# A change to a kernel

A Trainium2 kernel in raw Bass. Each change is traced through the code before it is run; then its result is given, and at the end why.

## The inputs

From the reference program:

~~~python
kernel_name = 'mk_conv_preact_d2_conv_nchw192_r2_d7508c'
~~~

The reference program's inputs, by name, type and shape:

~~~text
x: float32 [8, 96, 48, 48]
L0_conv_in_proj_w: float32 [384, 96]
L0_conv_conv_w: float32 [192, 1, 3, 3]
L0_conv_conv_b: float32 [192]
L0_conv_x_proj_w: float32 [4, 44, 192]
L0_conv_dt_w: float32 [4, 192, 12]
L0_conv_dt_b: float32 [4, 192]
L0_conv_A_logs: float32 [768, 16]
L0_conv_Ds: float32 [768]
L0_conv_ln_w: float32 [192]
L0_conv_ln_b: float32 [192]
L0_conv_out_proj_w: float32 [96, 192]
L1_conv_w_qkv: float32 [288, 96]
L1_conv_w_dw: float32 [288, 1, 3, 3]
L1_conv_w_proj: float32 [96, 96]
~~~

## The kernel

This version passes the check below. Parts that the changes do not touch are left out, as marked.

~~~python
from contextlib import ExitStack
import numpy as np
import concourse.bass as bass
from concourse import mybir
F32 = mybir.dt.float32
BF16 = mybir.dt.bfloat16
ALU = mybir.AluOpType
ACT = mybir.ActivationFunctionType
C, H, W = 96, 48, 48
L = H * W
HL = L // 2
DI, DA, DB = 192, 128, 64
K, N, R = 4, 16, 12
PC = 384
NPC = L // PC
SC = 2 * PC
NG = DI // 32
TG = 4
SPT = L // SC
SPG = TG * SPT
DSTEPS = NG * SPG
BODY = 2 * SPG
NS = NG // 2
NT = NG * TG
YP = L // 16
HEADS, HD = 8, 12
HG = 4
MB = L // 128
TERMS = 9
KEY_DMAS = 3
KS_ORDER = (0, 2, 1, 3)
NORMS = 4
DT_ROWS = {0: 0, 2: 32, 1: 64, 3: 96}
BC_ROWS = {1: 0, 3: 32, 0: 64, 2: 96}
SCALE = float(HD) ** -0.5
NEAR_1 = 2.0 ** -round(np.log2(L))
GN_EPS, LN_EPS, NORM_EPS = 1e-5, 1e-5, 1e-12
PADW = W + 2
PADL = (H + 2) * PADW
PAD2 = (H // 2 + 2) * PADW
RD, LEAD = 6, 5
LN_EXP_TABLES = "natural_log_exp_and_others"
DVE_CHAIN = 35
PIECES = MB * HG
PER_STEP = PIECES // BODY
STRETCHES = K * NS
FRONT = K * NS - NS
CHUNKS = NPC
XC = PC + 2 * W
FRONT_UNITS = tuple((3 + 3 * (c - 2) + i, c, part) for c in range(2, NPC) for i, part in enumerate(("gelu", "out")))
FRONT_SUMS = (4, 7, 10, 13)
PAD10 = 10 * PADW
COPY_O, DEN_MM, DEN_LN, DEN_EXP, DIVIDE, PROJ_MM, PROJ_EV, RESIDUAL = 1, 3, 3, 4, 5, 8, 8, 16
JOBS = 3
LOAD_JOB = (0, 5, 11)
JOB_START = (4, 9, 15)
ACT_STAGES = {"abs": 0, "relu": 0, "exp": 1, "ln": 1}
POOL_STAGES = {"add": 3, "times_u": 4, "u0": 5, "u_rest": 6, "u1": 7, "u2": 8}
ACT_JOBS = sorted((JOB_START[j] + t, j, i, n) for j in range(JOBS) for i, (n, t) in enumerate(ACT_STAGES.items()))
POOL_JOBS = sorted((JOB_START[j] + t, j, i, n) for j in range(JOBS) for i, (n, t) in enumerate(POOL_STAGES.items()))
NA, NP = len(ACT_JOBS), len(POOL_JOBS)
def place(jobs, j, name):
    return 1 + next(i for i, x in enumerate(jobs) if x[1] == j and x[3] == name)
LATE = 6
def step_scores(t, late=False):
    if late:
        return range(4 * max(t - LATE, 0), 4 * max(t + 1 - LATE, 0))
    return range(PER_STEP * t, PER_STEP * (t + 1))
# ... lines 69 to 81 left out
    before = {x: order[i - ring] if i >= ring else None for i, x in enumerate(order)}
    return slots, before, order
RING = 7
SCAN_RING = 2
class Chain:
    def __init__(self, engine, sem, b, count):
        self.engine, self.sem, self.base, self.count, self.n = engine, sem, b * count, count, 0
    def mark(self, ins):
        ins.then_inc(self.sem, 1)
        self.n += 1
        return self.n
    def wait(self, n=None):
        self.engine.wait_ge(self.sem, self.base + (self.n if n is None else n))
    def link(self, ins):
        self.mark(ins)
        self.wait()
    def end(self):
        assert self.n == self.count, (self.n, self.count)
def build(nc, NB, a, out):
    ctx = ExitStack()
    with ctx:
        def sb(name, shape, dt=F32):
            return ctx.enter_context(nc.sbuf_tensor(name, shape, dt))
        def sem(name):
            return ctx.enter_context(nc.semaphore(name))
# ... lines 107 to 182 left out
        ps = ctx.enter_context(nc.psum_tensor("ps", [128, 8, 512], F32))
        BANK_Y, BANK_PV = 6, 7
        flat = ps[:, :, :].rearrange("p b c -> p (b c)")
        U0 = 2 * 512
        xn_dram = nc.dram_tensor("xn_scratch", [NB, C, L], F32).ap()
        u_dram = nc.dram_tensor("u_scratch", [NB, 2, DI, L], F32).ap()
        xd_dram = nc.dram_tensor("xd_scratch", [NB, 2, 128, L], F32).ap()
        part_dram = nc.dram_tensor("part_scratch", [2, NG, 3, 32, L], BF16).ap()
        delta_dram = nc.dram_tensor("delta_scratch", [2, DI, L], F32).ap()
        y_dram = nc.dram_tensor("y_scratch", [2, DI, L], F32).ap()
        qk_dram = nc.dram_tensor("qk_scratch", [2, HEADS, 3, HD, L], BF16).ap()
        names = """w_loaded const_set eps_set skip_summed xr_loaded gn_stat gn_mean gn_dev gn_var
# ... lines 195 to 200 left out
            v_tr v_ev v_ones pv_zero qs_loaded s_done exp_done pv_done o_copied den_done den_act on_ready
            pj_done pj_ev xo_done out_stored dve_chain""".split()
        s = {n: sem(n) for n in names}
        passed = {e.engine: sem(f"passed_{n}") for n, e in (("act", nc.scalar), ("dve", nc.vector),
# ... lines 205 to 212 left out
        def piece(c):
            return slice(c * PC, (c + 1) * PC)
        def bank(i, p=128, n=PC):
            return ps[0:p, i, 0:n]
        def rows(c):
            hf = c // (NPC // 2)
            return slice(64 * hf, 64 * hf + 64), piece(c % (NPC // 2))
        def square(ap):
            return ap.rearrange("p (h w) -> p h w", w=W)
        def swapped(ap):
            return ap.rearrange("p (h w) -> p w h", w=W)
        def window(pad, tap, n=H):
            dy, dx = divmod(tap, 3)
            return pad.rearrange("p (h w) -> p h w", w=PADW)[:, dy:dy + n, dx:dx + W]
        def pad_rows(pad, r, n=PC // W):
            return pad.rearrange("p (h w) -> p h w", w=PADW)[:, r:r + n, 1:1 + W]
        def at_least(engine, name, value):
            if not (isinstance(value, int) and value <= 0):
                engine.wait_ge(s[name], value)
        def of_batch(dram, b):
            return dram[bass.ds(b, 1)]
        def chunk_rows(c):
            return (1 if c == 0 else 0), (9 if c == NPC - 1 else 10)
        def back_units():
            tmp = [job_buf[0:C, i * HL:(i + 1) * HL] for i in range(3)]
            work = [(window(qkv_pads[2], tap)[:, hf * (H // 2):(hf + 1) * (H // 2), :],
                     qkv_taps[:, 18 + tap:19 + tap], square(qkv[2][:, hf * HL:(hf + 1) * HL]))
                    for tap in range(9) for hf in range(2)]
            return work, [square(x) for x in tmp], 2
        def unit_products(act, b, units, fb, front_part):
            work, tmp, direct = units
            for n, (src, w, dst) in enumerate(work):
                i = n - direct
                if i >= 3:
                    act.wait_ge(s["tap_added"], b * 16 + i - 2)
                act.activation(dst if i < 0 else tmp[i % 3], src, ACT.Copy, scale=w).then_inc(s["tap_mult"], 1)
                if fb is not None:
                    for when, c, part in FRONT_UNITS:
                        if when == n:
                            front_part(fb, c, part)
        def unit_sums(pool, b, units, fb, transpose_chunk):
            work, tmp, direct = units
            for n, (_, _, dst) in enumerate(work):
                i = n - direct
                if i < 0:
                    continue
                pool.wait_ge(s["tap_mult"], b * 18 + n + 1)
                if i >= direct:
                    pool.wait_ge(s["tap_added"], b * 16 + i - direct + 1)
                pool.tensor_tensor(dst, dst, tmp[i % 3], ALU.add).then_inc(s["tap_added"], 1)
                if fb is not None and n in FRONT_SUMS:
                    transpose_chunk(fb, 2 + FRONT_SUMS.index(n))
        def job_split(engine, kidx, q, j, name, first):
            BI = kidx * NS + q
            d, m = jobs_f[j % 2]
            P = jobs_p[j % 2]
            def own(stage):
                engine.wait_ge(s["job_pool"], BI * NP + place(POOL_JOBS, j, stage))
# ... lines 271 to 295 left out
        def rep_third(j, kk, i):
            slot = j * (SPT + 1) + (i - kk) % (SPT + 1)
            return rep[:, slot * SC:(slot + 1) * SC]
        def chunk(kk, i):
            cc = SPT - 1 - i if KS_ORDER[kk] >= 2 else i
            return slice(cc * SC, (cc + 1) * SC)
        def u_slot(t, lo=0, hi=SC):
            return flat[:, U0 + t % 2 * 1024 + lo:U0 + t % 2 * 1024 + hi]
        def norms_done(fb):
            if isinstance(fb, int) and fb < 2:
                return 3 * fb + 1
            return fb + 3
        def stat_bank(fb):
            return 1 if isinstance(fb, int) and fb == 1 else 2
        def front_bank(fb):
            return 1 if isinstance(fb, int) and fb == 1 else BANK_Y
        loads = [(in_proj, "in_projT"), (conv_w[0], "conv_w_a"), (conv_w[1], "conv_w_b"),
                 (conv_bias[0], "conv_b_a"), (conv_bias[1], "conv_b_b"), (x_proj[0], "x_proj_a"),
# ... lines 314 to 320 left out
        W_LOADED = 16 * len(loads)
        def apart(engine):
            engine.sem_inc(passed[engine.engine], 1)
# ... lines 324 to 339 left out
        def stretches(engine, body):
            for q in range(NS):
                with engine.Fori(0, 1):
                    body(q, q == 0)
        block = ctx.enter_context(nc.Block())
        @block.sync
        def _(sp):
            for dst, name in loads:
                sp.dma_start(dst[:, :], a[name]).then_inc(s["w_loaded"], 16)
            def load_st(kk, g):
                src = part_dram[kk % 2, g].rearrange("s d l -> (s d) l")
                sp.dma_start(st[g % 2], src).then_inc(st_loaded[g % 2], 16)
            def load_delta(kidx, kk, n):
                if n == DA // 8 * SPT:
                    sp.wait_ge(delta_stored[0], (kidx + 1) * (NS * 48))
                    apart(sp)
                T, i = divmod(n, SPT)
                cc = SPT - 1 - i if KS_ORDER[kk] >= 2 else i
                row = delta_dram[kk % 2, 8 * T:8 * T + 8, cc * SC:(cc + 1) * SC]
                if not (isinstance(kidx, int) and kidx == 0 and n < RD):
                    sp.wait_ge(s["h_ready"], kidx * DSTEPS + n - (RD - 1))
                sp.dma_start(da_ring[n % RD], bass.AP(row.tensor, row.offset, [[L, 8], [0, N], [1, SC]]))\
                  .then_inc(delta_loaded[n % RD], 16)
            def first_deltas(kidx, kk, n):
                if n == 0:
                    sp.wait_ge(delta_stored[0], ((kidx + 1) * NS - 1) * 48 + 16)
                    apart(sp)
                    sp.wait_ge(delta_stored[1], (kidx + 1) * (NS * 16))
                    apart(sp)
                load_delta(kidx, kk, n)
            def load_rep(b, kk, i):
                k = KS_ORDER[kk]
                cc = SPT - 1 - i if k >= 2 else i
                for j in range(2):
                    r = BC_ROWS[k] + N * j
                    row = of_batch(xd_dram, b)[0, k % 2, r:r + N, cc * SC:(cc + 1) * SC]
                    sp.dma_start(rep_third(j, kk, i), bass.AP(row.tensor, row.offset, [[0, 8], [L, N], [1, SC]]))\
                      .then_inc(rep_loaded[i], 16)
            def store_y(kk, q, j0, j1):
                for j in range(j0, j1):
                    rows8 = y_dram[kk // 2, 8 * 2 * TG * q:8 * 2 * TG * (q + 1), j * YP:(j + 1) * YP]
                    src = y_acc[8 * j:8 * j + 8, 2 * TG * YP * q:2 * TG * YP * (q + 1)]
                    sp.dma_start(rows8.rearrange("(t d) r -> d t r", d=8),
                                 src.rearrange("p (t r) -> p t r", r=YP)).then_inc(s["y_stored"], 16)
            def store_delta(kidx, kk, q, j):
                BI = kidx * NS + q
                sp.wait_ge(s["job_pool"], BI * NP + place(POOL_JOBS, j, "add"))
                d = jobs_f[j % 2][0]
                if j < 2:
                    sp.dma_start(delta_dram[kk % 2, 0:DA, (2 * q + j) * PC:(2 * q + j + 1) * PC], d)\
                      .then_inc(delta_stored[j], 16)
                else:
                    for hf in range(2):
                        sp.dma_start(delta_dram[kk % 2, DA:DI, hf * HL + q * PC:hf * HL + (q + 1) * PC],
                                     d[64 * hf:64 * hf + 64, :]).then_inc(delta_stored[0], 16)
            def store_job(kidx, kk, q, j):
                BI = kidx * NS + q
                sp.wait_ge(s["job_pool"], BI * NP + place(POOL_JOBS, j, "u2"))
                for g in range(4):
                    src = jobs_p[j % 2][32 * g:32 * g + 32, :, :]
                    if j < 2:
                        group, col = g, (2 * q + j) * PC
                    else:
                        group, col = 4 + g % 2, (g // 2) * HL + q * PC
                    dst = part_dram[kk % 2, group, :, :, col:col + PC].rearrange("r d l -> d r l")
                    sp.dma_start(dst, src).then_inc(part_stored[j % 2], 16)
            def load_job(b, kidx, k, q, j):
                BI = kidx * NS + q
# ... lines 408 to 475 left out
            def load_chunk(fb, c):
                at_least(sp, "f_in", 2 * (fb * CHUNKS + c))
                apart(sp)
                lo, hi = chunk_rows(c)
                src = of_batch(xn_dram, fb)[0, :, (8 * c - 1 + lo) * W:(8 * c - 1 + hi) * W]
                sp.dma_start(xc[:, lo * W:hi * W], src).then_inc(s["f_chunk"], 16)
            def first_chunk(fb):
                sp.wait_ge(s["f_xn"], (fb + 1) * 16)
                apart(sp)
                load_chunk(fb, 0)
            def front_chunks(fb):
                for c in range(CHUNKS):
                    if c + 1 < CHUNKS:
                        load_chunk(fb, c + 1)
                    front_step(fb, c + 1, 20)
                    front_step(fb, c + 1, 23)
                for f in (CHUNKS + 1, CHUNKS + 2):
                    for t in range(BODY):
                        front_step(fb, f, t)
            def front_stored(fb):
                sp.wait_ge(s["f_xds"], (fb + 1) * 192)
                apart(sp)
                sp.wait_ge(s["f_uts"], (fb + 1) * 48)
                apart(sp)
                sp.wait_ge(s["f_us"], (fb + 1) * 192)
                apart(sp)
            def load_keys(hg, c):
                src = qk_dram[1, hg * HG:(hg + 1) * HG, :, :, c * SC:(c + 1) * SC].rearrange("h r d l -> (r d) h l")
                for t in range(KEY_DMAS):
                    dst = k_parts[3 * t * HD:3 * (t + 1) * HD, :, c * SC:(c + 1) * SC]
                    sp.dma_start(dst, src).then_inc(ks_loaded[c], 16)
            def load_queries(i, t0=0, t1=TERMS):
                hg, n = divmod(i, NPC)
                for t in range(t0, t1):
                    src = qk_dram[0, hg * HG:(hg + 1) * HG, t // 3, :, piece(n)].rearrange("h d l -> d h l")
                    sp.dma_start(q_ring[t * HD:(t + 1) * HD, i % 2, :, :], src).then_inc(s["qs_loaded"], 16)
            def next_keys(ab, i, c):
                sp.wait_ge(s["s_done"], (ab * STRETCHES + i) * PIECES + (c + 1) * (PIECES // SPT))
                load_keys(1, c)
            def stretch(b, kk, q, ab, more):
# ... lines 516 to 526 left out
                for t in range(BODY):
# ... lines 528 to 534 left out
                    if prep and t in LOAD_JOB:
                        load_job(nb, kidx + 1, nk, q, LOAD_JOB.index(t))
                    if ab is not None and i + 1 < STRETCHES and 0 <= t - (12 if i == 0 else 1) < 3:
                        r = t - (12 if i == 0 else 1)
                        if r == 0:
                            sp.wait_ge(s["s_done"], (ab * STRETCHES + i) * PIECES + 1)
                        load_queries(i + 1, 3 * r, 3 * r + 3)
                    if turn and t == 10:
# ... lines 543 to 558 left out
                        store_job(kidx, kk, NS - 1, 2)
                    if prep:
                        for j in range(JOBS):
                            if t == JOB_START[j] + 6:
                                store_delta(kidx + 1, (kk + 1) % K, q, j)
                            if t == JOB_START[j] + 11:
                                store_job(kidx + 1, (kk + 1) % K, q, j)
                    if t == JOB_START[1] + 12 and last and same:
                        BI = (kidx + 1) * NS + q
                        sp.wait_ge(s["ubc"], kidx * DSTEPS + q * BODY + SPG)
                        apart(sp)
                        sp.wait_ge(part_stored[0], BI * 128 + 64)
                        apart(sp)
                        sp.wait_ge(part_stored[1], (BI + 1) * 64)
                        load_st(kk + 1, 0)
                if not last:
                    sp.wait_ge(s["ubc"], kidx * DSTEPS + (q + 1) * BODY)
                    load_st(kk, 2 * q + 3)
                elif same:
                    sp.wait_ge(s["ubc"], (kidx + 1) * DSTEPS)
                    load_st(kk + 1, 1)
                    for c in range(1, SPT):
                        sp.wait_ge(s["hc_ready"], (kidx + 1) * DSTEPS - (SPT - c))
                        load_rep(b, kk + 1, c)
                elif more:
                    store_job(kidx + 1, 0, NS - 1, 2)
                if turn:
                    next_keys(ab, i, 2)
            def store_parts(b):
                for t in range(2):
                    sp.wait_ge(s["a_s3"], b * 2 + t + 1)
                    for r in range(3):
                        sp.dma_start(qk_dram[t, :, r], parts[t][r]).then_inc(s["a_stored"], 16)
            def first_queries_keys():
                load_queries(0)
                for c in range(SPT):
                    load_keys(0, c)
            def start():
                front_step(0, 0, 0)
                front_step(0, 0, 19)
                first_chunk(0)
                front_chunks(0)
                front_stored(0)
                for q in range(NS):
                    for j in range(JOBS):
                        load_job(0, 0, KS_ORDER[0], q, j)
                        store_delta(0, 0, q, j)
                        store_job(0, 0, q, j)
            def enter(b):
                later = not (isinstance(b, int) and b == 0)
                if later:
                    store_parts(b - 1)
                    sp.wait_ge(s["v_ev"], b * 5)
                    apart(sp)
                for i in range(SPT):
                    load_rep(b, 0, i)
                for n in range(LEAD):
                    first_deltas(b * K, 0, n)
                sp.wait_ge(part_stored[0], (b * K + 1) * NS * 128)
                apart(sp)
                sp.wait_ge(part_stored[1], (b * K + 1) * NS * 64)
                apart(sp)
                for g in range(2):
                    load_st(0, g)
                if later:
                    sp.wait_ge(s["a_stored"], b * 96)
                    apart(sp)
                    first_queries_keys()
            def directions(b, ab, more, fb):
                for kk in range(K):
                    kidx = b * K + kk
                    if kk + 1 == K and more:
                        front_stored(b + 1)
                        if fb is not None:
                            front_step(fb, 0, 0)
                    stretches(sp, lambda q, first: stretch(b, kk, q, ab, more))
                    if kk % 2:
                        sp.wait_ge(s["y_ev"], (kidx + 1) * NT)
                        store_y(kk, NS - 1, 0, 16)
            def store_out(ab):
                sp.wait_ge(s["xo_done"], (ab + 1) * STRETCHES)
                apart(sp)
                sp.dma_start(out[bass.ds(ab, 1), :, :].rearrange("b c l -> (b c) l"), xres[:, :])\
                  .then_inc(s["out_stored"], 16)
                sp.wait_ge(s["out_stored"], (ab + 1) * 16)
                apart(sp)
            def back(b, fb):
                if not (isinstance(b, int) and b == NB - 1):
                    sp.wait_ge(part_stored[0], ((b + 1) * K + 1) * (NS * 128))
                    apart(sp)
                    sp.wait_ge(part_stored[1], ((b + 1) * K + 1) * (NS * 64))
                    apart(sp)
                    sp.wait_ge(delta_stored[0], ((b + 1) * K + 1) * (NS * 48))
                    apart(sp)
                    sp.wait_ge(delta_stored[1], ((b + 1) * K + 1) * (NS * 16))
                    apart(sp)
                if not (isinstance(b, int) and b == 0):
                    sp.wait_ge(s["pj_ev"], b * STRETCHES)
                    apart(sp)
                sp.dma_start(xn, of_batch(xn_dram, b)[0]).then_inc(s["xn_loaded"], 16)
                if fb is not None:
                    front_step(fb, 0, 19)
                sp.wait_ge(s["y_stored"], (b + 1) * (2 * NS * 256))
                apart(sp)
                if fb is not None:
                    first_chunk(fb)
                sp.dma_start(y[0], y_dram[0, 0:DA, :]).then_inc(s["y_loaded"], 16)
                sp.dma_start(yt[0], y_dram[1, 0:DA, :]).then_inc(s["y_loaded"], 16)
                for hf in range(2):
                    p = slice(64 * hf, 64 * hf + 64)
                    sp.dma_start(y[1][p, :], y_dram[0, DA:DI, hf * HL:(hf + 1) * HL]).then_inc(s["y_loaded"], 16)
                    sp.dma_start(yt[1][p, :], y_dram[1, DA:DI, :]).then_inc(s["y_loaded"], 16)
                sp.dma_start(u[0], of_batch(u_dram, b)[0, 0, 0:DA, :]).then_inc(s["u_loaded"], 16)
                for hf in range(2):
                    p = slice(64 * hf, 64 * hf + 64)
                    sp.dma_start(u[1][p, :], of_batch(u_dram, b)[0, 0, DA:DI, hf * HL:(hf + 1) * HL])\
                      .then_inc(s["u_loaded"], 16)
                if not (isinstance(b, int) and b == 0):
                    store_out(b - 1)
                sp.dma_start(xres[:, :], a["x"][bass.ds(b, 1), :, :].rearrange("b c l -> (b c) l"))\
                  .then_inc(s["xr_loaded"], 16)
                if fb is not None:
                    front_chunks(fb)
            def attention(ab):
                store_parts(ab)
                sp.wait_ge(s["a_stored"], (ab + 1) * 96)
                apart(sp)
                first_queries_keys()
                for i in range(STRETCHES):
                    if i + 1 < STRETCHES:
                        sp.wait_ge(s["s_done"], (ab * STRETCHES + i) * PIECES + 1)
                        load_queries(i + 1)
                    if i + 1 == NPC:
                        for c in range(SPT):
                            next_keys(ab, i, c)
                store_out(ab)
            batches(sp, start, enter, directions, back, attention)
        @block.gpsimd
        def _(pool):
            def front_step(fb, f, t):
                if f == 0 and 14 <= t < 17:
                    i = t - 14
                    if i == 0:
                        pool.wait_ge(s["f_std"], (fb + 1) * 2)
                        apart(pool)
                    x = xs[:, i * SC:(i + 1) * SC]
                    pool.tensor_scalar(x, x, f_gn[:, 0:1], f_gn[:, 4:5], ALU.subtract, ALU.mult)\
                        .then_inc(s["f_norm"], 1)
                if f in (1, CHUNKS) and t == 0:
                    n = fb * CHUNKS + f - 1
                    at_least(pool, "f_in", 2 * n)
                    apart(pool)
                    lo = 0 if f == 1 else 9
                    pool.memset(xc[:, lo * W:(lo + 1) * W], 0.0).then_inc(s["f_edge"], 1)
                if 2 <= f <= CHUNKS + 1 and t in (1, 2):
                    c, n = f - 2, fb * CHUNKS + f - 2
                    if t == 1:
                        pool.wait_ge(s["f_gelu"], 2 * n + 2)
                        apart(pool)
                        if c == 0:
                            pool.wait_ge(s["f_xn"], (fb + 1) * 16)
                            apart(pool)
                        dst = ut_buf[0][:, :].rearrange("p (w h) -> p h w", h=H)[:, 8 * c:8 * c + 8, :]
                        pool.tensor_copy(dst, square(uc[0][:, :])).then_inc(s["f_ut"], 1)
                    else:
                        dst = ut_buf[1][0:64, :].rearrange("p (w h) -> p h w", h=H)[:, 8 * c:8 * c + 8, :]
                        pool.tensor_copy(dst, square(uc[1][:, :])[:, :, 0:24]).then_inc(s["f_ut"], 1)
            def transpose_chunk(fb, c):
                if c == 0:
                    front_step(fb, 1, 0)
                for t in (1, 2):
                    front_step(fb, c + 2, t)
                if c == 3:
                    front_step(fb, CHUNKS, 0)
            def start():
                pool.memset(pads[0][:, :], 0.0)
                pool.memset(pads[1][:, :], 0.0).then_inc(s["pads_zero"], 1)
                for c in range(CHUNKS):
                    transpose_chunk(0, c)
            def leftover(f, t, n):
                if t == DIVIDE:
                    pool.wait_ge(s["den_act"], f * 2)
                    pool.tensor_tensor(att_o, att_o, att_r, ALU.mult).then_inc(s["on_ready"], 1)
                if t == RESIDUAL:
                    pool.wait_ge(s["pj_ev"], f)
                    x = xres[:, bass.ds(n * PC, PC)]
                    pool.tensor_tensor(x, x, att_p, ALU.add).then_inc(s["xo_done"], 1)
            def last_leftover(ab):
                for t in (DIVIDE, RESIDUAL):
                    leftover((ab + 1) * STRETCHES, t, NPC - 1)
            def chunk_before(kk, q, first):
                return (kk % 2) * NS + q - 1 if not (first and kk == 2) else NPC - 1
            def directions(b, ab, more, fb):
                for kk in range(K):
                    kidx, inside = b * K + kk, ab is None
                    def stretch(q, first):
                        for t in range(BODY):
                            X = kidx * DSTEPS + q * BODY + t
# ... lines 757 to 764 left out
                            if ab is not None and not (first and kk == 0):
                                leftover(ab * STRETCHES + kk * NS + q, t, chunk_before(kk, q, first))
                            if inside and kk * NS + q < FRONT:
                                front_step(1, kk * NS + q, t)
# ... lines 769 to 775 left out
            def attention(ab):
                for kk in range(K):
                    def stretch(q, first):
                        if not (first and kk == 0):
                            for t in (DIVIDE, RESIDUAL):
                                leftover(ab * STRETCHES + kk * NS + q, t, chunk_before(kk, q, first))
                    stretches(pool, stretch)
                last_leftover(ab)
            def back(b, fb):
                if fb is not None:
                    transpose_chunk(fb, 0)
                    transpose_chunk(fb, 1)
                pool.wait_ge(s["y_summed"], b + 1)
                apart(pool)
                pool.memset(qkv_pads[0], 0.0)
                pool.memset(qkv_pads[1], 0.0)
                pool.wait_ge(s["o_mm"], (b + 1) * NPC)
                apart(pool)
                pool.memset(qkv_pads[2], 0.0).then_inc(s["qkv_zero"], 1)
                unit_sums(pool, b, back_units(), fb, transpose_chunk)
                pool.wait_ge(s["a_stored"], (b + 1) * 96)
                apart(pool)
            batches(pool, start, lambda b: None, directions, back, attention)
        @block.scalar
        def _(act):
# ... lines 801 to 806 left out
            def group_std(b):
                act.wait_ge(s["gn_var"], b + 1)
                act.activation(gn[:, 2:3], ps[0:C, 7, 1:2], ACT.Sqrt, bias=gn_eps[0:C, :]).then_inc(s["gn_std"], 1)
            def job_stage(kidx, k, q, j, name, bk, first):
                BI = kidx * NS + q
                d, m = jobs_f[j % 2]
                bias = dt_bias[j // 2][:, k:k + 1]
                def own(stage):
                    act.wait_ge(s["job_act"], BI * NA + place(ACT_JOBS, j, stage))
# ... lines 816 to 884 left out
            def front_pads(fb, c):
                n = fb * CHUNKS + c
                for i, p in ((0, 128), (1, 64)):
                    act.wait_ge(s["f_in"], 2 * n + i + 1)
                    apart(act)
                    if i == 0:
                        at_least(act, "f_conv", 2 * n)
                        apart(act)
                    dst = pads[i][:, :].rearrange("p (h w) -> p h w", w=PADW)[:, :, 1:1 + W]
                    act.copy(dst, square(ps[0:p, i, 0:XC])).then_inc(s["f_pad"], 1)
# ... lines 895 to 917 left out
            def first_chunks(fb, chunks):
                front_pads(fb, 0)
                for c in range(chunks):
                    front_part(fb, c, "gelu")
                    front_part(fb, c, "out")
            def project_out(fb, i):
                act.wait_ge(s["f_xp"], fb * 12 + i + 1)
                apart(act)
                at_least(act, "f_xds", (fb * 12 + i) * 16)
                apart(act)
                act.copy(xd_stage[:, :], bank(front_bank(fb))).then_inc(s["f_xd"], 1)
            def stretch(b, kk, q, first, ab, more, scan=True):
# ... lines 930 to 934 left out
                if att:
                    f = ab * STRETCHES + kk * NS + q
                def job_stages(kidx, q, t, names, slots):
                    for when, j, _, name in ACT_JOBS:
                        if when == t and name in names:
                            job_stage(kidx, KS_ORDER[(kk + 1) % K], q, j, name, slots["job", j], False)
# ... lines 941 to 963 left out
            def leftover(f, t, den_bank, proj_bank):
                if t == DEN_LN:
                    act.wait_ge(s["den_done"], f)
                    act.activation(att_r, bank(den_bank), ACT.Ln, scale=NEAR_1).then_inc(s["den_act"], 1)
                if t == DEN_EXP:
                    act.wait_ge(s["den_act"], f * 2 - 1)
                    act.activation(att_r, att_r, ACT.Exp, scale=-1.0).then_inc(s["den_act"], 1)
                if t == PROJ_EV:
                    act.wait_ge(s["pj_done"], f)
                    act.activation(att_p, bank(proj_bank, C), ACT.Copy, scale=NEAR_1).then_inc(s["pj_ev"], 1)
            def last_leftover(ab, fb):
                for t in (DEN_LN, DEN_EXP, PROJ_EV):
                    if t == PROJ_EV and fb is not None:
                        front_step(fb, 0, 14)
                    if ab is not None:
                        leftover((ab + 1) * STRETCHES, t, 0, 1)
            def start():
                act.preload_act_table_set(LN_EXP_TABLES)
                act.wait_ge(s["pads_zero"], 1)
                front_step(0, 0, 14)
                first_chunks(0, CHUNKS)
                for i in range(CHUNKS):
                    project_out(0, CHUNKS + i)
                for q in range(NS):
                    for when, j, _, name in ACT_JOBS:
                        job_stage(0, KS_ORDER[0], q, j, name, 4 + j % 2, q == 0)
            def directions(b, ab, more, fb):
                act.preload_act_table_set(LN_EXP_TABLES)
                for kk in range(K):
                    stretches(act, lambda q, first: stretch(b, kk, q, first, ab, more))
                last_leftover(ab, fb)
# ... lines 995 to 1057 left out
            def attention(ab):
                for kk in range(K):
                    stretches(act, lambda q, first: stretch(None, kk, q, first, ab, False, False))
                last_leftover(ab, None)
            batches(act, start, lambda b: None, directions, back, attention)
        @block.vector
        def _(dve):
# ... lines 1065 to 1127 left out
            def mult_b(kidx, kk, q, t, first):
                if first and t < SPT:
                    dve.wait_ge(rep_loaded[t], 32 * (kidx + 1))
                dve.wait_ge(s["ubc"], kidx * DSTEPS + q * BODY + (t + 1))
                dve.tensor_tensor(u_slot(t), u_slot(t), rep_third(0, kk, t % SPT), ALU.mult)\
                   .then_inc(s["b_ready"], 1)
            def scan_chunk(kidx, kk, q, t, first):
                X = kidx * DSTEPS + q * BODY + t
# ... lines 1136 to 1150 left out
            def y_evacuate(kidx, q, T, add, parts_of=None):
                if parts_of is not None:
                    dve.wait_ge(s["a_stored"], (parts_of + 1) * 96)
                dve.wait_ge(s["hc_used"], kidx * NT + q * (2 * TG) + (T + 1))
                dst = y_acc[:, bass.ds(q * (2 * TG * YP) + T * YP, YP)]
                if add:
                    dve.tensor_tensor(dst, bank(BANK_Y, n=YP), dst, ALU.add).then_inc(s["y_ev"], 1)
                else:
                    dve.tensor_copy(dst, bank(BANK_Y, n=YP)).then_inc(s["y_ev"], 1)
            def leftover(f, t):
                if t == COPY_O:
                    dve.wait_ge(s["pv_done"], f * MB)
                    dve.tensor_copy(att_o, bank(BANK_PV)).then_inc(s["o_copied"], 1)
            def stretch(b, kk, q, first, ab, more, scan=True):
# ... lines 1165 to 1167 left out
                for t in range(BODY):
# ... lines 1169 to 1175 left out
                    if att and not att_first:
                        leftover(ab * STRETCHES + kk * NS + q, t)
                    if scan and inside and kk * NS + q < FRONT:
                        front_step(1, kk * NS + q, t)
                    if scan:
                        scan_chunk(kidx, kk, q, t, first)
            def front_norm(fb):
                dve.wait_ge(s["f_std"], (fb + 1) * 2)
                apart(dve)
                dve.tensor_scalar(xs, xs, f_gn[:, 0:1], f_gn[:, 4:5], ALU.subtract, ALU.mult)\
                   .then_inc(s["f_norm"], 1)
            def front_sums(fb):
                for t in range(3, 7):
                    front_step(fb, 0, t)
            def start():
                front_sums(0)
                front_step(0, 0, 10)
                front_norm(0)
                for q in range(NS):
                    for when, j, _, name in POOL_JOBS:
                        job_split(dve, 0, q, j, name, q == 0)
            def directions(b, ab, more, fb):
                for kk in range(K):
                    kidx = b * K + kk
                    stretches(dve, lambda q, first: stretch(b, kk, q, first, ab, more))
                    if kk + 1 == K and fb is not None:
                        front_sums(fb)
                    for T in (2 * TG - 2, 2 * TG - 1):
                        y_evacuate(kidx, NS - 1, T, kk % 2)
                if ab is not None:
                    leftover((ab + 1) * STRETCHES, COPY_O)
                if fb is not None:
                    front_step(fb, 0, 10)
# ... lines 1209 to 1226 left out
                def both(c):
                    part, cols = rows(c)
                    return ((0, slice(0, 128), y[0][:, piece(c)]), (1, part, y[1][part, cols]))
# ... lines 1230 to 1287 left out
            def attention(ab):
                for kk in range(K):
                    stretches(dve, lambda q, first: stretch(None, kk, q, first, ab, False, False))
                leftover((ab + 1) * STRETCHES, COPY_O)
            batches(dve, start, lambda b: None, directions, back, attention)
        @block.tensor
        def _(pe):
            pe.wait_ge(s["w_loaded"], W_LOADED)
            def group_stats(b):
                pe.wait_ge(s["gn_stat"], b + 1)
                pe.matmul(ps[0:C, 7, 0:1], group_mean[:, :], mv[:, 0:1], start=True, stop=True)\
                  .then_inc(s["gn_mean"], 1)
                pe.wait_ge(s["gn_dev"], b + 1)
                pe.matmul(ps[0:C, 7, 1:2], group_mean[:, :], gn[:, 3:4], start=True, stop=True)\
                  .then_inc(s["gn_var"], 1)
                pe.wait_ge(s["xn_ready"], b + 1)
# ... lines 1304 to 1348 left out
            def odd_projection(fb, c):
                if c == 0:
                    pe.wait_ge(s["f_ut"], (fb + 1) * (2 * CHUNKS))
                    pe.wait_ge(s["f_ut1"], (fb + 1) * CHUNKS)
                pe.wait_ge(s["f_xd"], fb * 12 + 6 + c)
                part = slice(64 * (c // 3), 64 * (c // 3) + 64)
                pe.matmul(bank(front_bank(fb)), x_proj[0][:, 128:256], ut_buf[0][:, piece(c)],
                          start=True, stop=False)
                pe.matmul(bank(front_bank(fb)), x_proj[1][part, 128:256], ut_buf[1][part, piece(c % 3)],
                          start=False, stop=True).then_inc(s["f_xp"], 1)
            def front_in(fb, c):
                n = fb * CHUNKS + c
                pe.wait_ge(s["f_chunk"], (n + 1) * 16)
                if c in (0, CHUNKS - 1):
                    pe.wait_ge(s["f_edge"], fb * 2 + (1 if c == 0 else 2))
                at_least(pe, "f_pad", 2 * n)
                for i, p, w in ((0, 128, slice(0, DA)), (1, 64, slice(DA, DI))):
                    pe.matmul(bank(i, p, XC), in_proj[:, w], xc[:, :], start=True, stop=True).then_inc(s["f_in"], 1)
# ... lines 1367 to 1386 left out
            def first_chunks(fb, chunks):
                front_in(fb, 0)
                for c in range(chunks):
                    front_chunk(fb, c)
            def conv_taps(fb, i, tap0):
                p = (128, 64)[i]
                for tap in range(tap0, min(tap0 + 2, 9)):
                    ins = pe.matmul(square(bank(front_bank(fb), p)), conv_w[i][:, tap * p:(tap + 1) * p],
                                    window(pads[i][:, :], tap, 8), start=(tap == 0), stop=(tap == 8))
                    if tap == 8:
                        ins.then_inc(s["f_conv"], 1)
            def pick(t):
                i = t // SPT % TG
                return pick_channel[:, i * 128:(i + 1) * 128]
            def broadcast_u(kidx, kk, q, t, first):
                X = kidx * DSTEPS + q * BODY + t
                if not (first and t < 2):
                    pe.wait_ge(s["h_ready"], X - 1)
                src = st[t // SPG][:, chunk(kk, t % SPT)]
                pe.matmul(u_slot(t, 0, 512), pick(t), src[:, 0:512], start=True, stop=True)
                pe.matmul(u_slot(t, 512, SC), pick(t), src[:, 512:SC], start=True, stop=True).then_inc(s["ubc"], 1)
            def sum_tile(kidx, q, T, i, first=False):
                if i == 0:
                    pe.wait_ge(s["hc_ready"], kidx * DSTEPS + q * BODY + (T + 1) * SPT)
                    if not (first and T == 0):
                        pe.wait_ge(s["y_ev"], kidx * NT + q * (2 * TG) + T)
                for j in range(4):
                    col = (4 * j + i) * YP
                    ins = pe.matmul(ps[32 * j:32 * j + 32, BANK_Y, 0:YP], sum_states[:, 32 * i:32 * i + 32],
                                    hc[T % 2][:, col:col + YP], start=(i == 0), stop=(i == 3))
                if i == 3:
                    ins.then_inc(s["hc_used"], 1)
            def values(hg, f, m, wait_copied):
                pe.wait_ge(s["exp_done"], f * PIECES + (m + 1) * HG)
                if wait_copied:
                    pe.wait_ge(s["o_copied"], f)
                for h in range(HG):
                    ins = pe.matmul(ps[32 * h:32 * h + 13, BANK_PV, 0:PC], v_cols[:, m * HEADS + hg * HG + h, :],
                                    probs[(m % 2) * HG + h], start=(m == 0), stop=(m == MB - 1))
                ins.then_inc(s["pv_done"], 1)
            def denominators(f, bk):
                pe.wait_ge(s["o_copied"], f)
                pe.matmul(bank(bk), pick_den[:, :], att_o, start=True, stop=True).then_inc(s["den_done"], 1)
            def project(hg, f, bk):
                pe.wait_ge(s["on_ready"], f)
                pe.matmul(bank(bk, C), proj_w[:, hg * C:(hg + 1) * C], att_o, start=True, stop=True)\
                  .then_inc(s["pj_done"], 1)
            def job(kidx, k, j, q, bk):
                pe.wait_ge(job_loaded[j], (kidx * NS + q + 1) * (32, 32, 64)[j])
                if j < 2:
                    ins = pe.matmul(bank(bk), dt_proj[0][:, k * DA:(k + 1) * DA], job_d[:, piece(j)],
                                    start=True, stop=True)
                else:
                    for hf in range(2):
                        ins = pe.matmul(ps[64 * hf:64 * hf + 64, bk, 0:PC], dt_proj[1][:, k * DB:(k + 1) * DB],
                                        job_d[:, piece(hf)], start=True, stop=True)
                ins.then_inc(s["dt_mm"], 1)
            def stretch(b, kk, q, first, ab, more, scan=True):
# ... lines 1445 to 1450 left out
                slots, before, order = ring_slots(att, prev, prep, scan)
                f = ab * STRETCHES + kk * NS + q if att else None
                BI = (kidx + 1) * NS + q if prep else None
                def free(item):
# ... lines 1455 to 1463 left out
                        return
                    kind, n = before[item]
                    if kind == "score":
                        pe.wait_ge(s["exp_done"], f * PIECES + (n + 1))
                    elif kind == "den":
                        pe.wait_ge(s["den_act"], f * 2 - 1)
                    elif kind == "proj":
                        pe.wait_ge(s["pj_ev"], f)
                    else:
                        pe.wait_ge(s["job_act"], BI * NA + place(ACT_JOBS, n, "relu"))
                def score(p):
                    m, h = divmod(p, HG)
                    if p == 0:
                        pe.wait_ge(s["qs_loaded"], (f + 1) * (16 * TERMS))
                    free(("score", p))
                    if h == 0 and m % (MB // SPT) == 0 and (first and kk % 2 == 0):
                        pe.wait_ge(ks_loaded[m // (MB // SPT)], (ab * 2 + hg + 1) * (16 * KEY_DMAS))
                    pe.matmul(bank(slots["score", p]), k_parts[:, h, m * 128:(m + 1) * 128],
                              q_ring[:, (kk * NS + q) % 2, h, :],
                              start=True, stop=True).then_inc(s["s_done"], 1)
                if scan:
                    pe.wait_ge(st_loaded[0], (kidx * NS + q + 1) * 16)
                def sum_part(t, n):
                    T, i = (t // SPT - 1, n) if t % SPT else (t // SPT - 2, 2 + n)
                    if T >= 0:
                        sum_tile(kidx, q, T, i, first)
                    elif not first:
                        sum_tile(kidx, q - 1, T + 2 * TG, i)
                def next_job(j):
                    free(("job", j))
                    job(kidx + 1, KS_ORDER[(kk + 1) % K], j, q, slots["job", j])
                next_m = 0
                for t in range(BODY):
                    now = list(step_scores(t, scan and att_first)) if att else []
                    if scan and t == SPG:
                        pe.wait_ge(st_loaded[1], (kidx * NS + q + 1) * 16)
                    if scan:
                        broadcast_u(kidx, kk, q, t, first)
                    if scan and t % SPT != 1:
                        sum_part(t, 0)
                    if prev and t == DEN_MM:
                        free(("den", 0))
                        denominators(f, slots["den", 0])
                    if prev and t == PROJ_MM:
                        free(("proj", 0))
                        project(prev_hg, f, slots["proj", 0])
                    if prep and t in JOB_START:
                        next_job(JOB_START.index(t))
                    for p in now[0:1]:
                        score(p)
                    if scan and t % SPT != 1:
                        sum_part(t, 1)
                    for p in now[1:2]:
                        score(p)
                    if att and t == 0 and prev:
                        values(prev_hg, f - 1, MB - 1, False)
                    while now and next_m * HG + HG - 1 < now[0]:
                        values(hg, f, next_m, next_m == 0 and prev)
                        next_m += 1
                    for p in now[2:]:
                        score(p)
                    if scan and inside and kk * NS + q < FRONT:
                        front_step(1, kk * NS + q, t)
            def last_leftover(ab, fb):
                f = (ab + 1) * STRETCHES if ab is not None else None
                if ab is not None:
                    values(1, f - 1, MB - 1, False)
                if fb is not None:
                    front_step(fb, 0, 9)
                if ab is not None:
                    denominators(f, 0)
                if fb is not None:
                    front_step(fb, 0, 13)
                if ab is not None:
                    project(1, f, 1)
            def start():
                front_step(0, 0, 9)
                front_step(0, 0, 13)
                first_chunks(0, CHUNKS)
                for c in range(CHUNKS):
                    odd_projection(0, c)
                for q in range(NS):
                    for j in range(JOBS):
                        if j == 2:
                            pe.wait_ge(s["job_act"], q * NA + place(ACT_JOBS, 0, "relu"))
                        elif q:
                            pe.wait_ge(s["job_act"], q * NA)
                        job(0, KS_ORDER[0], j, q, 4 + j % 2)
            def directions(b, ab, more, fb):
                for kk in range(K):
                    stretches(pe, lambda q, first: stretch(b, kk, q, first, ab, more))
                    for n in range(8 * TG - 6, 8 * TG):
                        sum_tile(b * K + kk, NS - 1, n // 4, n % 4)
                last_leftover(ab, fb)
            def back(b, fb):
                if fb is not None:
                    first_chunks(fb, 2)
                    pe.wait_ge(s["f_pad"], 2 * (fb * CHUNKS + 3))
                pe.wait_ge(s["y_summed"], b + 1)
                def over_channels(dst, w, x, c):
                    part, cols = rows(c)
                    pe.matmul(dst, w[0], x[0], start=True, stop=False)
                    return pe.matmul(dst, w[1][part, :], x[1], start=False, stop=True)
                for c in range(NPC + 1):
                    if c < NPC:
                        if c >= 2:
                            pe.wait_ge(s["ln_cent"], b * NPC + c - 1)
                        part, cols = rows(c)
                        over_channels(bank(c % 2), (mean192[:, :], mean192), (y[0][:, piece(c)], y[1][part, cols]),
                                      c).then_inc(s["ln_mean"], 1)
                    if c:
                        pe.wait_ge(s["ln_sq"], b * NPC + c)
                        if c >= 3:
                            pe.wait_ge(s["ln_log"], b * NPC + c - 2)
                        j = (c - 1) % 2
                        part, _ = rows(c - 1)
                        over_channels(bank(2 + j), (mean192[:, :], mean192), (sq[j][0], sq[j][1][part, :]), c - 1)\
                            .then_inc(s["ln_var"], 1)
                pe.wait_ge(s["ln_cent"], (b + 1) * NPC)
                pe.wait_ge(s["xn_loaded"], 16 * (b + 1))
                for c in range(NPC + 1):
                    if c < NPC:
                        if c >= 2:
                            pe.wait_ge(s["z_act"], b * NPC + c - 1)
                        else:
                            pe.wait_ge(s["ln_log"], (b + 1) * NPC)
                        part, _ = rows(c)
                        j = 2 + 2 * (c % 2)
                        pe.matmul(bank(j), in_proj[:, DI:DI + DA], xn[:, piece(c)], start=True, stop=True)
                        pe.matmul(ps[part, j + 1, 0:PC], in_proj[:, DI + DA:2 * DI], xn[:, piece(c)],
                                  start=True, stop=True).then_inc(s["z_mm"], 1)
                    if c:
                        pe.wait_ge(s["g_ready"], b * NPC + c)
                        if c >= 3:
                            pe.wait_ge(s["o_ev"], b * NPC + c - 2)
                        part, cols = rows(c - 1)
                        over_channels(bank((c - 1) % 2, C), (out_proj[0][:, :], out_proj[1]),
                                      (y[0][:, piece(c - 1)], y[1][part, cols]), c - 1).then_inc(s["o_mm"], 1)
                group_stats(b)
                for c in range(NPC):
                    if c >= 2:
                        pe.wait_ge(s["qkv_ev"], b * NPC + c - 1)
                    for t in range(3):
                        ins = pe.matmul(bank(3 * (c % 2) + t, C), qkv_w[:, t * C:(t + 1) * C], xn[:, piece(c)],
                                        start=True, stop=True)
                    ins.then_inc(s["qkv_mm"], 1)
                if fb is not None:
                    pe.wait_ge(s["qkv_ev"], (b + 1) * NPC)
                    for c in range(2, CHUNKS):
                        front_chunk(fb, c)
                for n in range(NORMS):
                    pe.wait_ge(s["n_sq"], b * NORMS + n + 1)
                    if n >= 2:
                        pe.wait_ge(s["n_max"], b * NORMS + n - 1)
                    for i in range(3):
                        ins = pe.matmul(bank(3 * (n % 2) + i, C), head_ones[:, :], nsq[n % 2][:, piece(i)],
                                        start=True, stop=True)
                    ins.then_inc(s["n_ss"], 1)
                    if fb is not None and n:
                        odd_projection(fb, n - 1)
                if fb is not None:
                    for c in range(3, CHUNKS):
                        odd_projection(fb, c)
                pe.wait_ge(s["n_max"], (b + 1) * NORMS)
                pe.wait_ge(s["tap_added"], (b + 1) * 16)
                for j in range(5):
                    if j >= 2:
                        pe.wait_ge(s["v_ev"], b * 5 + j - 1)
                    for m in range(4 * j, min(4 * j + 4, MB)):
                        col = (m % 4) * C
                        ins = pe.transpose(ps[:, 5 - j % 2, col:col + C], qkv[2][:, m * 128:(m + 1) * 128],
                                           ident[:, :])
                    ins.then_inc(s["v_tr"], 1)
                pe.wait_ge(s["v_ev"], (b + 1) * 5)
                pe.wait_ge(s["v_ones"], b + 1)
                pe.wait_ge(s["pv_zero"], b + 1)
            def attention(ab):
                for kk in range(K):
                    stretches(pe, lambda q, first: stretch(None, kk, q, first, ab, False, False))
                last_leftover(ab, None)
            batches(pe, start, lambda b: None, directions, back, attention)
def kernel(**inputs):
    import ml_dtypes
    import numpy as np
    import concourse.bacc as bacc
    from concourse.bass_utils import run_bass_kernel_spmd
    x = np.asarray(inputs["x"])
    NB = x.shape[0]
    w = {n.replace("L0_conv_", "").replace("L1_conv_", "l1_"): np.asarray(v) for n, v in inputs.items()}
    def cols(m):
        return m[0:DA], np.concatenate([m[DA:DI], m[DA:DI]])
    f32 = np.float32
# ... lines 1656 to 1705 left out
    aps = {n[3:]: nc.dram_tensor(n, v.shape, mybir.dt.from_np(v.dtype), kind="ExternalInput").ap()
           for n, v in arrays.items()}
    out = nc.dram_tensor("out", (NB, C, L), F32, kind="ExternalOutput").ap()
# ... lines 1709 to 1712 left out
~~~

## The check

Each version is built for the chip and then run in the instruction-level simulator with its race detector on. The run must end, and the outputs must be finite and agree with the reference within bounds. A version can fail by a data race, a semaphore race, a deadlock, NaN or inf, wrong values, a read of memory that it has not written, or a refusal by the build. The simulator fills memory that was never written with NaN and refuses most reads of bytes that still belong to an earlier tile.

## Change 1, to the kernel above

~~~diff
--- before.py
+++ after.py
@@ -651,9 +651,6 @@
                     sp.wait_ge(delta_stored[0], ((b + 1) * K + 1) * (NS * 48))
                     apart(sp)
                     sp.wait_ge(delta_stored[1], ((b + 1) * K + 1) * (NS * 16))
-                    apart(sp)
-                if not (isinstance(b, int) and b == 0):
-                    sp.wait_ge(s["pj_ev"], b * STRETCHES)
                     apart(sp)
                 sp.dma_start(xn, of_batch(xn_dram, b)[0]).then_inc(s["xn_loaded"], 16)
                 if fb is not None:
@@ -1557,6 +1554,8 @@
                 last_leftover(ab, fb)
             def back(b, fb):
                 if fb is not None:
+                    if not (isinstance(b, int) and b == 0):
+                        pe.wait_ge(s["pj_ev"], b * STRETCHES)
                     first_chunks(fb, 2)
                     pe.wait_ge(s["f_pad"], 2 * (fb * CHUNKS + 3))
                 pe.wait_ge(s["y_summed"], b + 1)
~~~

### Trace

1. Hunk 1, `sp` in `back(b, fb)`: deletes the wait `sp.wait_ge(s["pj_ev"], b * STRETCHES)` and its `apart(sp)`, taken for every b other than the integer 0. It stood ahead of the load of `xn` and every later transfer of `back`. Hunk 2, `pe` in `back`: adds a wait on the same semaphore and value, inside `if fb is not None:`, before `first_chunks(fb, 2)`. Semaphore `pj_ev`; PSUM banks 0 and 1; buffers `xn`, `xc`, `y`, `yt`, `u`.

2. Value of the wait. STRETCHES = K * NS = 4 * 3 = 12. For ab = b-1, ACT's `leftover` runs PROJ_EV with f = ab*12+1 to ab*12+11 in the stretches, then f = (ab+1)*12 in `last_leftover`. That is 12 increments of `pj_ev` per batch, so 12*b is reached after ACT's last PROJ_EV for batch b-1. For b = 1 it is 12, for b = 2 it is 24.

3. Can the added PE wait hang? ACT's last PROJ_EV needs `pj_done` >= f, from `project(1, f, 1)` in PE's `last_leftover`, which PE issues before `back`. The increment needs nothing PE issues after the new wait. All increments printed come from ACT. No cycle, and no second incrementer appears.

4. What the old SP wait ordered. `last_leftover` on PE calls `denominators(f, 0)` and `project(1, f, 1)`, so the projection is written to bank 1. ACT then reads it: `act.activation(att_p, bank(proj_bank, C), ACT.Copy, scale=NEAR_1)` with `proj_bank` 1, and raises `pj_ev`. In the old code the transfers of `xc`, `y`, `yt` and `u` were all issued after SP saw that value, so whatever followed their completion also followed the bank 1 read.

5. Path with fb present. `front_in` writes `bank(i, p, XC)` for i = 0 and 1. The new wait stands on PE right before it, so bank 1 is written after ACT's read. That path closes by `pe.wait_ge(s["pj_ev"], b * STRETCHES)`.

6. Path with fb None and b > 0. Does it occur? `batches` is left out. The printed guards allow fb None independently of b: `back` on SP tests `b == NB - 1` separately, and a last batch has no later front to prepare, while `start` prepares batch 0 and `inside` stretches prepare batch 1. With NB >= 2 the last `back` therefore has b >= 1 and, as far as the printed structure shows, fb None.

7. On that path PE passes straight to `pe.wait_ge(s["y_summed"], b + 1)`. Trip c = 0 writes bank 0. Trip c = 1 has no `ln_cent` wait, since `if c >= 2` guards it, and writes `bank(c % 2)` = bank 1. Does `y_summed` imply the ACT read is done? Its increment is in left-out DVE lines. The inputs it needs are y, yt and perhaps u. On SP these follow `y_stored` >= (b+1)*(2*NS*256), which comes from `y_ev` of the scan and not from the attention leftovers. DVE's own last leftover is COPY_O, which waits `pv_done`, earlier than the projection.

8. Could `store_out(b - 1)` supply the order? It waits `xo_done` >= b*12, and pool raises that after `pj_ev`. On SP it stands after the y and u transfers are issued, so they do not depend on it; only the `xres` load does. Pool waits for `y_summed` in its `back` and gives nothing back before it. PE's own order only places its `project` before the c = 1 matmul, not ACT's read between them.

9. So ACT's read of bank 1, partitions 0 to 95, and PE's write of bank 1, all 128 partitions, have no printed ordering. The Trainium skill's PSUM page says a TensorE write and a ScalarE access to one bank and quadrant at once raise a collision, and hardware does not arbitrate.

10. `xn` load. It is now issued with only `part_stored` and `delta_stored` waits, which the last batch skips. Whether `xn` shares bytes with attention operands such as `att_o`, `att_p` or `proj_w` is in left-out allocation lines. The deleted wait directly ahead of it suggests that it may; this stays open. The same holds for `y` and `yt`.

11. Forecast: the semaphore count is sound, and nothing hangs. The front path is closed by the new PE wait, but the path without a front loses the order between ACT's last projection read of bank 1 and PE's mean matmul at c = 1. An unseen wait behind `y_summed` could still cover it. The expected first failure is an unordered access pair, in PSUM or on the early `xn` load.

Verdict before the run: it fails with a data race (chance of passing: 14 in 100).

### Result

The version failed with a data race.

~~~text
PsumBankConflict: PSUM bank conflict (core 0): PE WRITE(ps) and the earlier Activation READ(ps) both use PSUM bank 1, partitions 0-31, and nothing orders them: the earlier instruction is Activation instruction #9336 and engine PE is only synchronized with Activation instructions through #9335.
Prior Instruction I-28270 : ACT Activation wait:S[pj_done]>=72 out=[dt.float32@job_buf_set+2688:[[3840, 96], [1, 384]]] in=[dt.float32@ps_set+512:[[4096, 96], [1, 384]], 0, 0.00048828125, 0] func=ActivationFunctionType.Copy  update:S[pj_ev]++1
Current Instruction I-64102 :  PE Matmult out=[dt.float32@ps_set+512:[[4096, 128], [1, 384]]] in=[dt.float32@st_buf_set+384:[[4608, 128], [1, 384]], dt.float32@mean192_set:[[128, 128], [1, 128]]] start_tensor_calc=True stop_tensor_calc=False tile_size=(128, 128) tile_position=(0, 0) 
~~~

## Trying a fix

Steps 6 to 9 found this fault. `pj_done` >= 72 is 6 * STRETCHES, the last projection before `back` with b = 6; its ACT read of bank 1 meets PE's `mean192` write at c = 1. PE needs the `pj_ev` wait without a front too, hence outside the `fb` guard.

~~~diff
--- before.py
+++ after.py
@@ -1554,7 +1554,7 @@
                 last_leftover(ab, fb)
             def back(b, fb):
+                if not (isinstance(b, int) and b == 0):
+                    pe.wait_ge(s["pj_ev"], b * STRETCHES)
                 if fb is not None:
-                    if not (isinstance(b, int) and b == 0):
-                        pe.wait_ge(s["pj_ev"], b * STRETCHES)
                     first_chunks(fb, 2)
                     pe.wait_ge(s["f_pad"], 2 * (fb * CHUNKS + 3))
~~~

Every `back` after batch 0 now has PE wait for ACT's last projection read before it writes bank 0 or 1. PE issued the needed `project` earlier, so no cycle arises. The remaining risk is a DVE or SP access in the last `back` that relied on the deleted SP wait. The run reached the c = 1 matmul with the `xn` and `y` loads already issued, which makes such a second fault unlikely. Chance of passing: 85 in 100.

The patched version passed the check.

The run confirms that one PE wait ahead of both paths of `back` is enough under the check, also with the SP wait gone; the patched version was not run on a chip. The patch cures the fault and keeps the change. Without a front it holds the c = 0 matmul on bank 0 too, though only bank 1 needs the wait, so that overlap is given up. No other printed place calls for mending.

## Why change 1 failed

The rule is on the Trainium skill's PSUM page: a TensorE write and a ScalarE read of one bank and quadrant must be ordered. Before the change, SP held the `y` and `yt` loads behind `pj_ev`, and `y_summed` likely carried that order to PE; its DVE lines are left out. The moved wait is a cure because ACT raises `pj_ev` with the read itself. On a chip an overlap raises an error and mostly spoils the read; whether timing makes them overlap is not run.

The trace in hindsight. The forecast before the run was right, and its cause too. Steps 6, 7 and 9 decided it and hold.

Step 6 inferred the call with fb None from the printed guards, with `batches` left out; the result shows a call at b = 6 where the wait did not run. Steps 7 and 8 asked what `y_summed` depends on; the message settles that it did not carry ACT's read. Step 10's doubt over `xn`, `y` and `yt` is settled for the simulator only: the patched version keeps the SP wait deleted and draws no report.

To carry over. When a wait moves from a loading queue to the engine that reuses a PSUM bank, check that it, or another wait that carries the same order, runs on every path to that bank's next write, including calls where an optional stage such as `fb` is absent.
